# A change to a kernel

A Trainium2 kernel in raw Bass. Each change is traced through the code before it is run; then its result is given, and at the end why.

## The inputs

From the reference program:

~~~python
kernel_name = 'mk_adaln_ffn_d2_seqx_r4_64c977'
~~~

The reference program's inputs, by name, type and shape:

~~~text
x: float32 [64, 64, 256]
cond_1024: float32 [64, 256]
L0_cond_WQ_w: float32 [256, 1024]
L0_cond_WQ_b: float32 [1024]
L0_cond_WK_w: float32 [256, 1024]
L0_cond_WK_b: float32 [1024]
L0_cond_WV_w: float32 [256, 1024]
L0_cond_WV_b: float32 [1024]
L0_cond_WO_w: float32 [1024, 256]
L0_cond_WO_b: float32 [256]
L0_ffn_g_info: float32 [12, 2, 256]
L0_ffn_W_qkv: float32 [256, 768]
L0_ffn_W_proj: float32 [256, 256]
L0_ffn_b_proj: float32 [256]
L1_cond_Wx: float32 [256, 256]
L1_cond_Wh: float32 [256, 256]
L1_cond_b: float32 [256]
L1_ffn_router_w: float32 [256, 8]
L1_ffn_router_b: float32 [8]
L1_ffn_w1: float32 [8, 256, 1024]
L1_ffn_b1: float32 [8, 1024]
L1_ffn_w2: float32 [8, 1024, 256]
L1_ffn_b2: float32 [8, 256]
L1_ffn_ow1: float32 [256, 1024]
L1_ffn_ob1: float32 [1024]
L1_ffn_ow2: float32 [1024, 256]
L1_ffn_ob2: float32 [256]
~~~

## The kernel

This version passes the check below. Parts that the changes do not touch are left out, as marked.

~~~python
from contextlib import ExitStack
import numpy as np
import concourse.bass as bass
from concourse import mybir
ALU = mybir.AluOpType
ACT = mybir.ActivationFunctionType
F32 = mybir.dt.float32
BF16 = mybir.dt.bfloat16
U32 = mybir.dt.uint32
X = mybir.AxisListType.X
P = 128
B, L, D = 64, 64, 256
KT = D // P
PAIRS = B // 2
H0, HD0 = 16, 64
HT = H0 * HD0 // P
H1, HD1 = 16, 16
# ... lines 18 to 20 left out
NSLOT = H1 + 2
# ... lines 22 to 27 left out
def shape_constants():
    p = np.arange(P)
    ident = np.eye(P, dtype=np.float32)
    band = np.full((P, 2, W0), NEG, np.float32)
    for q in range(P):
        for head, first, extra in ((0, 1, 0), (1, 0, L)):
            for j in (q % L - 1, q % L, q % L + 1):
                if 0 <= j < L:
                    band[q, head, first + j] = 0.0
# ... lines 37 to 41 left out
    head16 = np.zeros((P, KT, H1), np.float32)
# ... lines 43 to 52 left out
    before = (b[:, None] < b[None]).astype(np.float32)
    e_minus = np.tile(np.arange(E, dtype=np.float32)[None] - E, (P, 1))
    own = (XROWS + np.arange(STEPS2)[None] * P + p[:, None]).astype(np.float32)
    parts = dict(ident=ident, band=band, head8=head8, head16=head16.reshape(P, -1), same_head=same_head,
# ... lines 57 to 62 left out
    return np.concatenate(list(parts.values()), 1), at
def bc(ap, shape):
    return ap.unsqueeze(len(ap.shape)).broadcast_to(shape)
def build(nc, t, CONST_AT):
    with ExitStack() as outer:
        def sbuf(ctx, name, shape, dt=F32):
            return ctx.enter_context(nc.sbuf_tensor(name, shape, dt))
        def sem(ctx, name):
            return ctx.enter_context(nc.semaphore(name))
        consts = sbuf(outer, "consts", [P, sum(w for _, w in CONST_AT.values())])
# ... lines 73 to 76 left out
        ident = const("ident")
        avw_d = nc.dram_tensor("avw_d", [B * H0, D], F32).ap()
# ... lines 79 to 82 left out
        fk = sbuf(outer, "fk", [P, KT, B * L])
        fv = sbuf(outer, "fv", [P, PAIRS, D])
        with ExitStack() as c:
            qgblk = sbuf(outer, "qgblk", [P, KT, H1])
            sims = sbuf(outer, "sims", [P, PAIRS, 2 * H1])
            star_pass(nc, c, sbuf, sem, t, const, ident, ident_h, consts, qgblk, fq, fk, fv, sims, avw_d, xtab_d)
        x1T = sbuf(outer, "x1T", [P, KT, L, B])
        with ExitStack() as l0:
            key_bias = sbuf(l0, "key_bias", [P, PAIRS, L], BF16)
            reg_bias = sbuf(l0, "reg_bias", [P, PAIRS, 2, L], BF16)
            with ExitStack() as c:
                classes(nc, c, sbuf, sem, const, ident, sims, key_bias, reg_bias)
            with ExitStack() as c:
                masked_pass(nc, c, sbuf, sem, t, const, ident, ident_h, fq, fk, fv, key_bias, reg_bias, x1T, x1_d)
        h_rows = fv
        room = fk[:].rearrange("p k n -> p (k n)")
        ew1 = [room[:, u * 4096:u * 4096 + 2048].rearrange("p (k n) -> p k n", k=KT) for u in range(2)]
        ew2 = [room[:, u * 4096 + 2048:u * 4096 + 4096].rearrange("p (k n) -> p k n", k=FT) for u in range(2)]
        with ExitStack() as l1:
# ... lines 102 to 104 left out
            with ExitStack() as c:
                recurrence(nc, c, sbuf, sem, t, const, ident, x1T, h_rows, logits, ytab_d,
                           ew1, ew2, eb1, e_loaded)
            with ExitStack() as c:
                experts(nc, c, sbuf, sem, t, const, ident, h_rows, logits, x1_d, xtab_d, ytab_d,
                        ew1, ew2, eb1, e_loaded)
def star_pass(nc, c, sbuf, sem, t, const, ident, ident_h, consts, qgblk, fq, fk, fv, sims, avw_d, xtab_d):
    wq = sbuf(c, "wq", [P, KT, H0 * HD0])
    wk = sbuf(c, "wk", [P, KT, H0 * HD0])
    wo = sbuf(c, "wo", [P, HT, D])
    wqkv = sbuf(c, "wqkv", [P, KT, 3 * D])
    bq, bk, bv = (sbuf(c, n, [P, HT]) for n in ("bq", "bk", "bv"))
    bo = sbuf(c, "bo", [P, KT])
    akT = sbuf(c, "akT", [P, HT, B])
    headones = const("head16").rearrange("p (t h) -> p t h", t=KT)
    band_h = sbuf(c, "band_h", [P, SPB // 2, 2 * W0], BF16)
    xrow = sbuf(c, "xrow", [P, D])
    avw = sbuf(c, "avw", [2 * H0, D])
    kblk = sbuf(c, "kblk", [P, HT, 2, 2 * (L + 1)])
    prob = sbuf(c, "prob", [P, H0, W0])
    pkey = sbuf(c, "pkey", [P, H0, L])
    acond = sbuf(c, "acond", [P, 2 * H0])
    mx, sm, aw = (sbuf(c, n, [P, H0]) for n in ("mx", "sm", "aw"))
    with ExitStack() as s:
        cond = sbuf(s, "cond", [B, D])
        condT = sbuf(s, "condT", [P, KT, B])
        avT = sbuf(s, "avT", [P, HT, B])
        wv = fk[:, :, 0:H0 * HD0]
        avw_rows = fv[0:B, 0:H0]
# ... lines 134 to 145 left out
        loads = [
# ... lines 147 to 150 left out
            (bo[:], t["L0_cond_WO_b"].rearrange("(m p) -> p m", p=P)),
            (g[:], t["L0_ffn_g_info"][0, 0].rearrange("(m p) -> p m", p=P)),
            (wk[:], t["L0_cond_WK_w"].rearrange("(k p) n -> p k n", p=P)),
            (wq[:], t["L0_cond_WQ_w"].rearrange("(k p) n -> p k n", p=P)),
            (wo[:], t["L0_cond_WO_w"].rearrange("(k p) n -> p k n", p=P)),
            (wqkv[:], t["L0_ffn_W_qkv"].rearrange("(k p) n -> p k n", p=P)),
        ]
        @block.sync
        def _(sp):
            for dst, src in loads:
                with nc.allow_non_contiguous_dma(reason="bias columns"):
                    sp.dma_start(dst, src).then_inc(loaded, 16)
# ... lines 163 to 168 left out
            sp.wait_ge(avw_done, H0 // 2)
            sp.dma_start(avw_d.rearrange("(b h) d -> b h d", h=H0), avw_rows).then_inc(avw_stored, 16)
# ... lines 171 to 173 left out
        def _(pe):
            pe.wait_ge(loaded, 16 * len(loads))
            for k in range(KT):
                m = pe.transpose(pst[:, 0, k * B:(k + 1) * B], cond[:, k * P:(k + 1) * P], ident[0:B, 0:B])
            m.then_inc(condT_ps, 1)
            pe.wait_ge(condT_done, 1)
            for w, out, ready in ((wk, psa[:, 0], ak_ps), (wv, psa[:, 1], av_ps)):
                if w is wv:
                    pe.wait_ge(wv_loaded, 16)
                for n in range(HT):
# ... lines 184 to 190 left out
            for n in range(H0 // 2):
                if n >= 2:
                    pe.wait_ge(avw_done, n - 1)
                for a in range(2):
                    m = pe.matmul(psv[:, 2 * (n % 2) + a, 0:D], avT[64 * a:64 * a + 64, n],
                                  wo[64 * a:64 * a + 64, n], start=True, stop=True)
                m.then_inc(avw_ps, 1)
        @block.vector
        def _(dve):
            dve.memset(zero[:], 0.0).then_inc(zero_set, 1)
            dve.memset(kblk[:], 0.0)
            dve.memset(acond[:], 0.0).then_inc(pad_set, 1)
            dve.wait_ge(loaded, 16 * len(loads))
            dve.tensor_copy(ident_h[:], ident)
# ... lines 205 to 210 left out
            dve.tensor_tensor(akT[:], psa[:, 0].rearrange("p (m b) -> p m b", b=B), bc(bk[:], [P, HT, B]),
                              ALU.add).then_inc(ak_done, 1)
            dve.wait_ge(av_ps, 1)
            dve.tensor_tensor(avT[:], psa[:, 1].rearrange("p (m b) -> p m b", b=B), bc(bv[:], [P, HT, B]),
# ... lines 215 to 220 left out
            dve.tensor_tensor(qgblk[:], headones, bc(gn[:], [P, KT, H1]), ALU.mult)
            for n in range(H0 // 2):
# ... lines 223 to 226 left out
            act.wait_ge(gs_ps, 1)
            act.activation(gn[:], pst[:, 1, 0:KT], ACT.Sqrt).then_inc(gs_root, 1)
    with ExitStack() as s:
        xT = sbuf(s, "xT", [P, KT, P])
        qT = sbuf(s, "qT", [P, HT, P])
        vblk = sbuf(s, "vblk", [P, HT, 2, P])
        probT = sbuf(s, "probT", [P, HT, P])
        acondT = sbuf(s, "acondT", [2 * H0, P])
        attT = sbuf(s, "attT", [P, HT, P])
        yT = sbuf(s, "yT", [P, KT, P])
        qs = sbuf(s, "qs", [P, KT, P])
        qq = sbuf(s, "qq", [P, KT, P])
        score = s.enter_context(nc.psum_tensor("score", [P, 4, 512], F32))
        bank = [s.enter_context(nc.psum_tensor(f"bank{n}", [P, 512], F32)) for n in range(4)]
        names = ("x_loaded avw_loaded xT_ps xT_done q_ps q_done k_ps k_done ak_set s_ps max_done sub_done exp_done "
                 "sum_done inv_done prob_done aw_done acond_done pT_ps pT_done aT_ps aT_done att_ps att_done y_ps y_done "
                 "f_ps fq_done fk_done qq_done fv_ps fv_done v_ps v_done sim_ps sim_done fq_kept")
        S = {n: sem(s, "a_" + n) for n in names.split()}
        block = s.enter_context(nc.Block())
        s4 = score[:].rearrange("p n c -> p (n c)")
        def slots(half):
            return score[:, 2 * half:2 * half + 2, 0:SPB * W0].rearrange("p n (s w) -> p n s w", w=W0)
        def half_of(ap, half):
            return ap[:, 8 * half:8 * half + 8]
        def prob4(half):
            return prob[:, 8 * half:8 * half + 8].rearrange("p (n s) w -> p n s w", s=SPB)
        @block.sync
        def _(sp):
            def load(i, first=False):
                if not first:
                    sp.wait_ge(S["xT_ps"], i)
                sp.dma_start(xrow[:], t["x"][bass.ds(i * 2, 2)].rearrange("b l d -> (b l) d")).then_inc(S["x_loaded"], 16)
                if not first:
                    sp.wait_ge(S["y_ps"], i)
                sp.dma_start(avw[:], avw_d[bass.ds(i * 2 * H0, 2 * H0)]).then_inc(S["avw_loaded"], 16)
# ... lines 262 to 294 stand in the diff
                for half in range(2):
# ... lines 296 to 335 stand in the diff
                for p in range(HT):
# ... lines 337 to 417 stand in the diff
            def softmax(i):
                for half in range(2):
                    dve.wait_ge(S["s_ps"], i * 2 + half + 1)
                    dve.tensor_reduce(half_of(mx, half).rearrange("p (n s) -> p n s", s=SPB), slots(half), X,
                                      ALU.max).then_inc(S["max_done"], 1)
                    dve.wait_ge(S["max_done"], i * 2 + half + 1)
                    dve.wait_ge(S["acond_done"], i)
                    dve.tensor_tensor(prob4(half), slots(half),
                                      bc(half_of(mx, half).rearrange("p (n s) -> p n s", s=SPB), [P, 2, SPB, W0]),
                                      ALU.subtract).then_inc(S["sub_done"], 1)
                for half in range(2):
                    dve.wait_ge(S["exp_done"], i * 2 + half + 1)
                    dve.tensor_reduce(half_of(sm, half), prob[:, 8 * half:8 * half + 8], X, ALU.add).then_inc(S["sum_done"], 1)
                    dve.wait_ge(S["sum_done"], i * 2 + half + 1)
                    dve.reciprocal(half_of(sm, half), half_of(sm, half)).then_inc(S["inv_done"], 1)
# ... lines 433 to 439 stand in the diff
                bias_out(i + 1)
                softmax(i + 1)
                sim_out(i)
            sim_out(PAIRS - 1)
        @block.scalar
# ... lines 445 to 464 stand in the diff
                    act.wait_ge(S["sub_done"], i * 2 + half + 1)
                    act.activation(prob[:, 8 * half:8 * half + 8], prob[:, 8 * half:8 * half + 8], ACT.Exp,
                                   scale=HD0 ** -0.5).then_inc(S["exp_done"], 1)
            def masked_out(i):
# ... lines 469 to 498 stand in the diff
        def _(pool):
            def condition_keys(i, first=False):
                if not first:
                    pool.wait_ge(S["v_ps"], i * 4)
                for a in range(2):
                    m = pool.tensor_tensor(kblk[:, :, :, a * (2 * L + 1)], akT[:, :, bass.ds(i * 2, 2)],
                                           bc(upper_lower[a].broadcast_to([P, HT]), [P, HT, 2]), ALU.mult)
                m.then_inc(S["ak_set"], 1)
            def normalise(i):
                for half in range(2):
                    pool.wait_ge(S["inv_done"], i * 2 + half + 1)
                    pool.wait_ge(S["pT_ps"], i * 2)
                    for a in range(2):
                        heads = slice(8 * half + a, 8 * half + 8, 2)
                        m = pool.tensor_tensor(pkey[:, heads], prob[:, heads, 1 - a:1 - a + L], bc(sm[:, heads], [P, 4, L]), ALU.mult)
                    m.then_inc(S["prob_done"], 1)
                pool.wait_ge(S["aT_ps"], i)
                for a in range(2):
                    m = pool.tensor_tensor(aw[:, a::2], prob[:, a::2, a * L], sm[:, a::2], ALU.mult)
                m.then_inc(S["aw_done"], 1)
                pool.wait_ge(S["aw_done"], i + 1)
                for q in range(2):
                    m = pool.tensor_tensor(acond[:, q * H0:(q + 1) * H0], aw[:], upper_lower[q].broadcast_to([P, H0]), ALU.mult)
                m.then_inc(S["acond_done"], 1)
            def keep_q(i):
                pool.wait_ge(S["fq_done"], i + 1)
                pool.tensor_copy(fq[:, :, bass.ds(i * P, P)], qs[:]).then_inc(S["fq_kept"], 1)
            condition_keys(0, True)
            normalise(0)
            with pool.Fori(0, PAIRS - 1) as i:
                condition_keys(i + 1)
                normalise(i + 1)
                keep_q(i)
            keep_q(PAIRS - 1)
def classes(nc, c, sbuf, sem, const, ident, sims, key_bias, reg_bias):
    n16 = [P, PAIRS, H1]
# ... lines 535 to 549 left out
    step = sem(c, "c_step")
    block = c.enter_context(nc.Block())
    @block.scalar
    def _(act):
        act.activation(root[:], sims[:, :, H1:2 * H1], ACT.Sqrt).then_inc(rooted, 1)
    @block.tensor
    def _(pe):
        pe.wait_ge(ext_done, 1)
        pe.transpose(ps_s[0:2, 0:P], ext[:], ident).then_inc(extT_ps, 1)
# ... lines 559 to 572 left out
    def _(dve):
        done = 0
        def then(ins):
            nonlocal done
            done += 1
            ins.then_inc(step, 1)
            dve.wait_ge(step, done)
# ... lines 580 to 588 left out
        then(dve.tensor_tensor(root[:], sims[:, :, 0:H1], inv[:], ALU.mult))
        then(dve.tensor_reduce(low[:], root[:], X, ALU.add))
        then(dve.tensor_scalar(sim[:], low[:], 1.0 / H1, None, ALU.mult))
# ... lines 592 to 597 left out
        dve.tensor_tensor(endrow[:], ident[0:2, 0:2], ends[:].broadcast_to([2, 2]), ALU.mult).then_inc(end_set, 1)
# ... lines 599 to 620 left out
def masked_pass(nc, c, sbuf, sem, t, const, ident, ident_h, fq, fk, fv, key_bias, reg_bias, x1T, x1_d):
    wp = sbuf(c, "wp", [P, KT, D])
    bp = sbuf(c, "bp", [P, D])
    xrow = sbuf(c, "mxrow", [P, D])
# ... lines 625 to 631 left out
    kblk = sbuf(c, "mkblk", [P, KT, 2, 8, L])
    vblk = sbuf(c, "mvblk", [P, 2, 8, 2 * HD1])
    prob = sbuf(c, "mprob", [P, NSLOT, L])
    probT = sbuf(c, "mprobT", [P, NSLOT // 2, P])
# ... lines 636 to 644 left out
    names = ("w_loaded x_loaded stored pads q_set k_set v_set mask_set rq_set kblk_set vblk_set s_ps max_done sub_done exp_done "
             "sum_done inv_done prob_done pT_ps pT_done o_ps o_done r_ps rmul_done rsum_done radd_done reg_done "
             "xb_done x_ps x1_done x1T_ps x1T_done")
    S = {n: sem(c, "m_" + n) for n in names.split()}
# ... lines 649 to 652 left out
    def _(sp):
        sp.dma_start(wp[:], t["L0_ffn_W_proj"].rearrange("(k p) n -> p k n", p=P)).then_inc(S["w_loaded"], 16)
        sp.dma_start(bp[:], t["L0_ffn_b_proj"].partition_broadcast(P)).then_inc(S["w_loaded"], 16)
        def step(i):
            sp.wait_ge(S["xb_done"], i)
            sp.dma_start(xrow[:], t["x"][bass.ds(i * 2, 2)].rearrange("b l d -> (b l) d")).then_inc(S["x_loaded"], 16)
            sp.wait_ge(S["x1_done"], i + 1)
            sp.dma_start(x1_d[bass.ds(i * 2, 2)].rearrange("b l d -> (b l) d"), x1[:]).then_inc(S["stored"], 16)
        step(0)
        with sp.Fori(1, PAIRS) as i:
            step(i)
        sp.wait_ge(S["stored"], 16 * PAIRS)
    @block.gpsimd
    def _(pool):
        def stage(i):
            pool.wait_ge(S["s_ps"], i)
            pool.tensor_copy(q[:], fq[:, :, bass.ds(i * P, P)]).then_inc(S["q_set"], 1)
            pool.tensor_copy(kb[:], fk[:, :, bass.ds(i * P, P)]).then_inc(S["k_set"], 1)
            pool.tensor_copy(mask[:, 0:L], key_bias[:, bass.ds(i, 1)].rearrange("p a b -> p (a b)"))
            pool.tensor_copy(mask[:, L:], reg_bias[:, bass.ds(i, 1)].rearrange("p a q b -> p (a q b)")).then_inc(S["mask_set"], 1)
# ... lines 673 to 679 left out
            for s in range(2):
                m = pool.tensor_tensor(kblk[:, 1, s], bc(head8, [P, 8, L]),
                                       kb[:, 1, s * L:(s + 1) * L].unsqueeze(1).broadcast_to([P, 8, L]), ALU.mult)
            m.then_inc(S["kblk_set"], 1)
        def stage_v(i):
            pool.wait_ge(S["r_ps"], i)
            pool.tensor_copy(v[:], fv[:, bass.ds(i, 1)].rearrange("p a b -> p (a b)")).then_inc(S["v_set"], 1)
# ... lines 687 to 689 left out
        def residual(i):
            pool.wait_ge(S["x_loaded"], i * 16 + 16)
            pool.wait_ge(S["x1_done"], i)
            pool.tensor_tensor(xb[:], xrow[:], bp[:], ALU.add).then_inc(S["xb_done"], 1)
        pool.memset(rq[:], 0.0).then_inc(S["pads"], 1)
        pool.memset(vblk[:], 0.0).then_inc(S["pads"], 1)
# ... lines 696 to 699 left out
        def step(i):
            normalise(i)
            stage(i + 1)
            residual(i)
            stage_v(i + 1)
        step(0)
        with pool.Fori(1, PAIRS - 1) as i:
            step(i)
# ... lines 708 to 710 left out
    def _(pe):
        def scores(i):
            pe.wait_ge(S["mask_set"], i + 1)
            pe.wait_ge(S["sub_done"], i)
            for n in range(2):
                pe.matmul(score[:, n], ident_h[:], mask[:, 0:L].unsqueeze(1).broadcast_to([P, 8, L]), start=True, stop=True)
            pe.matmul(score[:, 2, 0:2 * L], ident_h[:], mask[:, L:], start=True, stop=True)
            pe.wait_ge(S["rq_set"], i + 1)
            for k in range(KT):
                for s in range(2):
                    pe.matmul(score[64 * k:64 * k + 64, 2, s * L:(s + 1) * L], rq[:, k, s], kb[:, k, s * L:(s + 1) * L],
                              start=False, stop=True, skip_group_check=True)
            pe.wait_ge(S["kblk_set"], i * 2 + 2)
            for k in range(KT):
                for s in range(2):
                    m = pe.matmul(score[64 * s:64 * s + 64, k], q[:, k, s * L:(s + 1) * L],
                                  kblk[:, k, s].rearrange("p h n -> p (h n)"), start=False, stop=True, skip_group_check=True)
            m.then_inc(S["s_ps"], 1)
        def transposed(i):
# ... lines 730 to 732 left out
            for n in range(NSLOT // 2):
# ... lines 734 to 736 left out
                m = pe.transpose(out[:, (n % 4) * P:(n % 4 + 1) * P], prob[:, 2 * n:2 * n + 2].rearrange("p a k -> p (a k)"), ident)
                if n in (3, 7, 8):
                    m.then_inc(S["pT_ps"], 1)
        def weigh(i):
            pe.wait_ge(S["pT_done"], i * 3 + 3)
            pe.wait_ge(S["vblk_set"], i + 1)
            pe.wait_ge(S["o_done"], i)
            for s in range(2):
                for p in range(8):
                    r = 32 * (p % 4)
                    m = pe.matmul(po[r:r + 32, (p // 4) * P + s * L:(p // 4) * P + (s + 1) * L], vblk[:, s, p],
                                  probT[:, p, s * L:(s + 1) * L], start=True, stop=True, tile_position=(0, r))
            m.then_inc(S["o_ps"], 1)
            for k in range(KT):
                for s in range(2):
                    out = (pr[:, 0:KT * L], pt[0][:, 0:KT * L])[s]
                    m = pe.matmul(out[:, k * L:(k + 1) * L], v[64 * s:64 * s + 64, k * P:(k + 1) * P],
                                  probT[64 * s:64 * s + 64, 8, k * L:(k + 1) * L], start=True, stop=True)
# ... lines 755 to 760 left out
        def turned(i):
            pe.wait_ge(S["x1_done"], i + 1)
            for k in range(KT):
                m = pe.transpose(pt[1][:, k * P:(k + 1) * P], x1[:, k * P:(k + 1) * P], ident)
            m.then_inc(S["x1T_ps"], 1)
        pe.wait_ge(S["w_loaded"], 32)
        scores(0)
        def step(i):
            transposed(i)
            weigh(i)
            scores(i + 1)
            projected(i)
            turned(i)
        step(0)
        with pe.Fori(1, PAIRS - 1) as i:
            step(i)
# ... lines 777 to 781 left out
    def _(dve):
        def blocks(i):
            dve.wait_ge(S["k_set"], i + 1)
            for s in range(2):
                m = dve.tensor_tensor(kblk[:, 0, s], bc(head8, [P, 8, L]),
                                      kb[:, 0, s * L:(s + 1) * L].unsqueeze(1).broadcast_to([P, 8, L]), ALU.mult)
            m.then_inc(S["kblk_set"], 1)
        def softmax_top(i):
# ... lines 790 to 792 left out
            dve.tensor_tensor(prob[:], sflat, bc(mx[:], [P, NSLOT, L]), ALU.subtract).then_inc(S["sub_done"], 1)
# ... lines 794 to 798 left out
        def registers(i):
            dve.wait_ge(S["r_ps"], i + 1)
            for s, src in enumerate((pr[:, 0:KT * L], pt[0][:, 0:KT * L])):
                for k in range(KT):
                    m = dve.tensor_tensor(regh[:, 2 * k + s], src[:, k * L:k * L + 8 * REG].rearrange("p (h r) -> p h r", r=REG),
# ... lines 804 to 823 left out
        def step(i):
            blocks(i + 1)
            registers(i)
            softmax_top(i + 1)
            residual(i)
            softmax_sum(i + 1)
        step(0)
        with dve.Fori(1, PAIRS - 1) as i:
            step(i)
# ... lines 833 to 835 left out
    def _(act):
        def exps(i):
            act.wait_ge(S["sub_done"], i + 1)
            act.activation(prob[:], prob[:], ACT.Exp, scale=HD1 ** -0.5).then_inc(S["exp_done"], 1)
        def values(i):
            act.wait_ge(S["v_set"], i + 1)
            for s in range(2):
                src = v[64 * s:64 * s + 64].rearrange("p (n a d) -> p n a d", a=2, d=HD1)
                for a in range(2):
                    m = act.copy(vblk[64 * a:64 * a + 64, s, :, a * HD1:(a + 1) * HD1], src[:, :, a])
            m.then_inc(S["vblk_set"], 1)
        def weights(i):
            for n in range(3):
                act.wait_ge(S["pT_ps"], i * 3 + n + 1)
                w = 4 if n < 2 else 1
                act.copy(probT[:, 4 * n:4 * n + w].rearrange("p m n -> p (m n)"),
                         (pt[0], pt[1], px)[n][:, 0:w * P]).then_inc(S["pT_done"], 1)
        def out(i):
            act.wait_ge(S["o_ps"], i + 1)
            act.wait_ge(S["x_ps"], i)
            act.copy(oT[:].rearrange("p k n -> p (k n)"), po[:, 0:KT * P]).then_inc(S["o_done"], 1)
        def turned(i):
            act.wait_ge(S["x1T_ps"], i + 1)
            for k in range(KT):
                m = act.copy(x1T[:, k, :, bass.ds(i * 2, 2)].rearrange("p t s -> p s t"),
# ... lines 861 to 863 left out
        exps(0)
        def step(i):
            values(i)
            weights(i)
            out(i)
            exps(i + 1)
            turned(i)
        step(0)
        with act.Fori(1, PAIRS - 1) as i:
            step(i)
        values(PAIRS - 1)
        weights(PAIRS - 1)
        out(PAIRS - 1)
        turned(PAIRS - 1)
def recurrence(nc, c, sbuf, sem, t, const, ident, x1T, h_rows, logits, ytab_d, ew1, ew2, eb1, e_loaded):
# ... lines 879 to 889 left out
    py = c.enter_context(nc.psum_tensor("py", [P, 512], F32))
    pr = c.enter_context(nc.psum_tensor("prow", [P, 512], F32))
    names = ("loaded condT_ps h0_done h_ps h_done hid_ps hid_done y_ps y_done stored row_ps row_done logit_ps logit_done")
    S = {n: sem(c, "r_" + n) for n in names.split()}
# ... lines 894 to 896 left out
    def _(sp):
# ... lines 898 to 907 left out
        for dst, src in loads:
            with nc.allow_non_contiguous_dma(reason="bias columns"):
                sp.dma_start(dst, src).then_inc(S["loaded"], 16)
        for e in range(2):
            load_expert(nc, sp, t, e, ew1[e], ew2[e], eb1[e], e_loaded[e])
        with sp.Fori(0, STEPS2) as j:
            sp.wait_ge(S["y_done"], j + 1)
            sp.dma_start(ytok[bass.ds(j, 1)].rearrange("a p d -> p (a d)"), y[:]).then_inc(S["stored"], 16)
        sp.wait_ge(S["stored"], 16 * STEPS2)
    @block.tensor
    def _(pe):
        def inputs(j, u):
            for m in range(KT):
                for k in range(KT):
                    pe.matmul(ph[u][m][:, 0:P], wx[:, k, m * P:(m + 1) * P],
                              x1T[:, k, bass.ds(j * 2, 2)].rearrange("p t b -> p (t b)"),
                              start=(k == 0), stop=(k == KT - 1), skip_group_check=True)
        def step(j, u, par, first=False):
            src, o = (h[1 - u], B) if par == 0 else (h[u], 0)
            if first:
                pe.wait_ge(S["h0_done"], 1)
            else:
                pe.wait_ge(S["h_done"], j * 4 + 2 * par)
            for k in range(KT):
                for m in range(KT):
                    ins = pe.matmul(ph[u][m][:, par * B:(par + 1) * B], wh[:, k, m * P:(m + 1) * P], src[:, k, o:o + B],
                                    start=False, stop=True, skip_group_check=True)
                    if k == KT - 1:
                        ins.then_inc(S["h_ps"], 1)
# ... lines 937 to 946 left out
        def rows_and_logits(j, u):
            pe.wait_ge(S["row_done"], j)
            for k in range(KT):
                m = pe.transpose(pr[:, k * P:(k + 1) * P], h[u][:, k], ident)
            m.then_inc(S["row_ps"], 1)
            pe.wait_ge(S["logit_done"], j)
            pe.wait_ge(S["y_done"], j)
# ... lines 954 to 956 left out
        def mlp_down(j):
# ... lines 958 to 961 left out
            m.then_inc(S["y_ps"], 1)
        pe.wait_ge(S["loaded"], 160)
        for k in range(KT):
            m = pe.transpose(py[:, k * B:(k + 1) * B], cond[:, k * P:(k + 1) * P], ident[0:B, 0:B])
        m.then_inc(S["condT_ps"], 1)
        inputs(0, 0)
        step(0, 0, 0, True)
        step(0, 0, 1)
        def pair(j, u):
            inputs(j, u)
            step(j, u, 0)
            mlp_up(j - 1, 1 - u)
            step(j, u, 1)
# ... lines 975 to 977 left out
        with pe.Fori(1, STEPS2 // 2) as n:
# ... lines 979 to 984 left out
    def _(act):
        act.wait_ge(S["condT_ps"], 1)
        act.copy(h[1][:, :, B:], py[:, 0:KT * B].rearrange("p (k b) -> p k b", b=B)).then_inc(S["h0_done"], 1)
        with act.Fori(0, STEPS2 // 2) as n:
            for u in range(2):
                for par in range(2):
                    for m in range(KT):
                        act.wait_ge(S["h_ps"], n * 8 + (4 * u + 2 * par + m + 1))
                        act.activation(h[u][:, m, par * B:(par + 1) * B], ph[u][m][:, par * B:(par + 1) * B], ACT.Tanh,
                                       bias=b[:, m:m + 1]).then_inc(S["h_done"], 1)
    @block.vector
    def _(dve):
        dve.wait_ge(S["loaded"], 160)
        def two_steps(j):
# ... lines 999 to 1005 left out
            dve.tensor_copy(h_rows[:, bass.ds(j, 1)].rearrange("p a d -> p (a d)"), pr[:, 0:D]).then_inc(S["row_done"], 1)
            dve.wait_ge(S["logit_ps"], j + 1)
            dve.tensor_tensor(logits[:, bass.ds(j, 1)].rearrange("p a e -> p (a e)"), py[:, 0:E], rbias[:],
                              ALU.add).then_inc(S["logit_done"], 1)
            dve.wait_ge(S["y_ps"], j + 1)
            dve.wait_ge(S["stored"], j * 16)
            dve.tensor_tensor(y[:], py[:, 0:D], ob2[:], ALU.add).then_inc(S["y_done"], 1)
        two_steps(0)
        with dve.Fori(1, STEPS2) as j:
            two_steps(j)
def load_expert(nc, eng, t, e, w1, w2, b1, loaded):
    eng.dma_start(w1, t["L1_ffn_w1"][bass.ds(e, 1)].rearrange("a (k p) n -> p (a k) n", p=P)).then_inc(loaded, 16)
    eng.dma_start(w2, t["L1_ffn_w2"][bass.ds(e, 1)].rearrange("a (k p) n -> p (a k) n", p=P)).then_inc(loaded, 16)
    with nc.allow_non_contiguous_dma(reason="bias columns"):
        eng.dma_start(b1[:], t["L1_ffn_b1"][bass.ds(e, 1)].rearrange("a (m p) -> p (a m)", p=P)).then_inc(loaded, 16)
def experts(nc, c, sbuf, sem, t, const, ident, h_rows, logits, x1_d, xtab_d, ytab_d, ew1, ew2, eb1, e_loaded):
# ... lines 1022 to 1036 left out
    names = "b2_loaded hot_done rank_ps idx_done scattered xT_ps xT_done hid_ps hid_act hid_dve y_ps y_done"
    S = {n: sem(c, "e_" + n) for n in names.split()}
    step = sem(c, "e_step")
    x_loaded = [sem(c, f"e_x_loaded{u}") for u in range(2)]
# ... lines 1041 to 1047 left out
    def by_parity(ap, g, par):
        return ap.rearrange("b (j r) d -> b j r d", r=2)[:, bass.ds(g * 4, 4), par]
    @block.sync
    def _(sp):
# ... lines 1052 to 1054 left out
        def load_rows(e, u):
            sp.dma_start(xe[u][:, 0:2], xtab_d[bass.ds(e * CAP, 2 * P)].rearrange("(n p) d -> p n d", p=P)).then_inc(x_loaded[u], 16)
            sp.dma_start(xe[u][0:64, 2], xtab_d[bass.ds(e * CAP + 2 * P, 64)]).then_inc(x_loaded[u], 16)
        def store(e, u):
            sp.wait_ge(S["y_done"], e * 3 + 3)
            sp.dma_start(ytab_d[bass.ds(e * CAP, 2 * P)].rearrange("(n p) d -> p n d", p=P), ye[u][:, 0:2]).then_inc(y_stored[u], 16)
            sp.dma_start(ytab_d[bass.ds(e * CAP + 2 * P, 64)], ye[u][0:64, 2]).then_inc(y_stored[u], 16)
# ... lines 1062 to 1066 left out
        with sp.Fori(0, E // 2 - 1) as n:
# ... lines 1068 to 1074 left out
        with sp.Fori(0, GROUPS // 2 - 1) as n:
# ... lines 1076 to 1090 left out
    def _(pool):
        pool.wait_ge(S["idx_done"], 1)
        for j in range(STEPS2):
            pool.indirect_dma_start(xtab_d, bass.IndirectOffsetOnAxis(idx[:, j:j + 1], 0), h_rows[:, j], None).then_inc(S["scattered"], 16)
        for u in range(2):
            pool.wait_ge(y_stored[u], 32 * E // 2)
        for g in range(GROUPS):
            u = g % 2
            pool.wait_ge(out_stored[u], g // 2 * 32)
            for i in range(4):
                pool.indirect_dma_start(got[u][:, i], None, ytab_d,
                                        bass.IndirectOffsetOnAxis(idx[:, g * 4 + i:g * 4 + i + 1], 0)).then_inc(gathered[u], 16)
    @block.tensor
    def _(pe):
# ... lines 1105 to 1111 left out
        def turn(e, n, u):
            pe.wait_ge(x_loaded[u], n * 32 + 32)
            pe.wait_ge(S["xT_done"], e)
            for k in range(KT):
                for i, (o, w) in enumerate(CAPT):
                    m = pe.transpose(pxT[:, k, o:o + w], xe[u][0:w, i, k * P:(k + 1) * P], ident[0:w, 0:w])
            m.then_inc(S["xT_ps"], 1)
        def up(e, n, u):
            pe.wait_ge(S["xT_done"], e + 1)
# ... lines 1121 to 1126 left out
        def down(e, u):
            pe.wait_ge(S["hid_act"], e * 4 + 4)
            pe.wait_ge(S["hid_dve"], e * 4 + 4)
            for i, (o, w) in enumerate(CAPT):
                pe.wait_ge(S["y_done"], e * 3 + max(i - 1, 0))
                for f in range(FT):
                    m = pe.matmul(pyo[0 if i != 1 else 1][0:w, 0:D], hT[:, f, o:o + w], ew2[u][:, f], start=(f == 0), stop=(f == FT - 1))
                m.then_inc(S["y_ps"], 1)
# ... lines 1135 to 1141 left out
        with pe.Fori(1, E // 2 - 1) as n:
# ... lines 1143 to 1149 left out
    def _(act):
        def two(n):
            for u in range(2):
                e = n * 2 + u
                act.wait_ge(S["xT_ps"], e + 1)
                act.wait_ge(S["hid_ps"], e * FT)
                act.copy(xeT[:], pxT[:, :, 0:CAP]).then_inc(S["xT_done"], 1)
                for f in range(0, FT, 2):
                    act.wait_ge(S["hid_ps"], e * FT + (f + 1))
                    act.activation(hT[:, f], phid[f % 4][:, 0:CAP], ACT.Relu, bias=eb1[u][:, f:f + 1]).then_inc(S["hid_act"], 1)
        two(0)
        with act.Fori(1, E // 2) as n:
            two(n)
    @block.vector
    def _(dve):
        done = 0
        def then(ins):
            nonlocal done
            done += 1
            ins.then_inc(step, 1)
            dve.wait_ge(step, done)
# ... lines 1171 to 1190 left out
        def two(n):
            for u in range(2):
# ... lines 1193 to 1196 left out
                for i, (o, w) in enumerate(CAPT):
                    dve.wait_ge(S["y_ps"], e * 3 + (i + 1))
                    dve.wait_ge(y_stored[u], n * 32)
                    dve.tensor_tensor(ye[u][0:w, i], pyo[0 if i != 1 else 1][0:w, 0:D],
                                      b2[0:w, bass.ds(e, 1)].rearrange("p a d -> p (a d)"), ALU.add).then_inc(S["y_done"], 1)
        two(0)
        with dve.Fori(1, E // 2) as n:
            two(n)
        with dve.Fori(0, GROUPS // 2) as n:
# ... lines 1206 to 1227 left out
~~~

## The check

Each version is built for the chip and then run in the instruction-level simulator with its race detector on. The run must end, and the outputs must be finite and agree with the reference within bounds. A version can fail by a data race, a semaphore race, a deadlock, NaN or inf, wrong values, a read of memory that it has not written, or a refusal by the build. The simulator fills memory that was never written with NaN and refuses most reads of bytes that still belong to an earlier tile.

## Change 1, to the kernel above

~~~diff
--- before.py
+++ after.py
@@ -262,33 +262,40 @@
             load(0, True)
             with sp.Fori(1, PAIRS) as i:
                 load(i)
+        Q_BANK, K_BANK = (1, 3), (2, 0)
+        W_BANK, A_BANK, ATT_BANK, Y_BANK = (1, 3), 2, (1, 3), 0
+        V_BANK, F_BANK, FV_BANK, X_BANK, SIM_BANK = (2, 1, 3, 2), 0, 1, 3, 2
         @block.tensor
         def _(pe):
+            def turn_x(i):
+                pe.wait_ge(S["x_loaded"], i * 16 + 16)
+                for k in range(KT):
+                    m = pe.transpose(bank[X_BANK][:, k * P:(k + 1) * P], xrow[:, k * P:(k + 1) * P], ident)
+                m.then_inc(S["xT_ps"], 1)
             def project(i, first=False):
-                pe.wait_ge(S["x_loaded"], i * 16 + 16)
+                pe.wait_ge(S["xT_done"], i + 1)
                 if not first:
-                    pe.wait_ge(S["v_done"], i * 4)
-                for k in range(KT):
-                    m = pe.transpose(bank[2][:, k * P:(k + 1) * P], xrow[:, k * P:(k + 1) * P], ident)
-                m.then_inc(S["xT_ps"], 1)
-                if not first:
-                    pe.wait_ge(S["sim_done"], i - 1)
-                pe.wait_ge(S["xT_done"], i + 1)
+                    pe.wait_ge(S["fv_done"], i)
                 for half in range(2):
                     for n in range(4):
                         for k in range(KT):
-                            m = pe.matmul(bank[half][:, n * P:(n + 1) * P], wq[:, k, (4 * half + n) * P:(4 * half + n + 1) * P],
+                            m = pe.matmul(bank[Q_BANK[half]][:, n * P:(n + 1) * P],
+                                          wq[:, k, (4 * half + n) * P:(4 * half + n + 1) * P],
                                           xT[:, k], start=(k == 0), stop=(k == KT - 1))
                     m.then_inc(S["q_ps"], 1)
+                if not first:
+                    pe.wait_ge(S["sim_done"], i)
                 for half in range(2):
                     for n in range(4):
                         for k in range(KT):
-                            m = pe.matmul(bank[3 - half][:, n * P:(n + 1) * P], wk[:, k, (4 * half + n) * P:(4 * half + n + 1) * P],
+                            m = pe.matmul(bank[K_BANK[half]][:, n * P:(n + 1) * P],
+                                          wk[:, k, (4 * half + n) * P:(4 * half + n + 1) * P],
                                           xT[:, k], start=(k == 0), stop=(k == KT - 1))
                     m.then_inc(S["k_ps"], 1)
-            def attend(i, last=False):
+            def weights(i, last=False):
                 if last:
-                    pe.wait_ge(S["v_done"], i * 4 + 4)
+                    pe.wait_ge(S["xT_done"], i + 1)
+                    pe.wait_ge(S["fv_done"], i)
                     pe.wait_ge(S["sim_done"], i)
                 else:
                     pe.wait_ge(S["q_done"], i * 2 + 4)
@@ -296,40 +303,31 @@
                     pe.wait_ge(S["prob_done"], i * 2 + half + 1)
                     for n in range(4):
                         p = 4 * half + n
-                        m = pe.transpose(bank[half][:, n * P:(n + 1) * P], pkey[:, 2 * p:2 * p + 2].rearrange("p a k -> p (a k)"), ident)
+                        m = pe.transpose(bank[W_BANK[half]][:, n * P:(n + 1) * P],
+                                         pkey[:, 2 * p:2 * p + 2].rearrange("p a k -> p (a k)"), ident)
                     m.then_inc(S["pT_ps"], 1)
                 pe.wait_ge(S["acond_done"], i + 1)
                 if not last:
-                    pe.wait_ge(S["k_done"], i * 2 + 4)
-                pe.transpose(bank[3][0:2 * H0, 0:P], acond[:], ident).then_inc(S["aT_ps"], 1)
+                    pe.wait_ge(S["k_done"], i * 2 + 3)
+                pe.transpose(bank[A_BANK][0:2 * H0, 0:P], acond[:], ident).then_inc(S["aT_ps"], 1)
+            def attend(i):
+                pe.wait_ge(S["v_done"], i * 4 + 4)
                 for half in range(2):
-                    pe.wait_ge(S["v_done"], i * 4 + 2 * half + 2)
                     pe.wait_ge(S["pT_done"], i * 2 + half + 1)
-                    out = bank[2] if half == 0 else bank[0]
                     for n in range(4):
                         p = 4 * half + n
                         for q in range(2):
                             for a in range(2):
-                                m = pe.matmul(out[64 * a:64 * a + 64, n * P + q * L:n * P + (q + 1) * L],
+                                m = pe.matmul(bank[ATT_BANK[half]][64 * a:64 * a + 64, n * P + q * L:n * P + (q + 1) * L],
                                               vblk[:, p, q, 64 * a:64 * a + 64], probT[:, p, q * L:(q + 1) * L],
                                               start=True, stop=True)
                     m.then_inc(S["att_ps"], 1)
-                pe.wait_ge(S["att_done"], i * 2 + 2)
-                pe.wait_ge(S["aT_done"], i + 1)
-                pe.wait_ge(S["avw_loaded"], i * 16 + 16)
-                for n in range(KT):
-                    for p in range(HT):
-                        pe.matmul(bank[1][:, n * P:(n + 1) * P], wo[:, p, n * P:(n + 1) * P], attT[:, p],
-                                  start=(p == 0), stop=False)
-                    m = pe.matmul(bank[1][:, n * P:(n + 1) * P], avw[:, n * P:(n + 1) * P], acondT[:],
-                                  start=False, stop=True)
-                m.then_inc(S["y_ps"], 1)
-            def scores(i, first=False):
-                if not first:
-                    pe.wait_ge(S["sub_done"], i * 2)
+            def mask_scores(i):
+                pe.wait_ge(S["sub_done"], i * 2)
                 for n in range(4):
                     pe.matmul(score[:, n, 0:SPB * W0], ident_h[:], band_h[:].rearrange("p n w -> p (n w)"),
                               start=True, stop=True)
+            def scores(i):
                 pe.wait_ge(S["q_done"], i * 2 + 2)
                 pe.wait_ge(S["k_done"], i * 2 + 2)
                 pe.wait_ge(S["ak_set"], i + 1)
@@ -337,81 +335,93 @@
                     for q in range(2):
                         o = (p % 2) * 2 * W0
                         out = score[64 * q:64 * q + 64, p // 2, o:o + 2 * W0].rearrange("p (s w) -> p s w", w=W0)[:, :, 0:L + 1]
-                        m = pe.matmul(out, qT[:, p, q * L:(q + 1) * L], kblk[:, p, q].rearrange("p (s w) -> p s w", s=2), start=False,
-                                      stop=True, skip_group_check=True)
+                        m = pe.matmul(out, qT[:, p, q * L:(q + 1) * L], kblk[:, p, q].rearrange("p (s w) -> p s w", s=2),
+                                      start=False, stop=True, skip_group_check=True)
                     if p % 4 == 3:
                         m.then_inc(S["s_ps"], 1)
-            def masked_qkv(i):
+            def through_wo(i):
+                pe.wait_ge(S["att_done"], i * 2 + 2)
+                pe.wait_ge(S["aT_done"], i + 1)
+                pe.wait_ge(S["avw_loaded"], i * 16 + 16)
+                for n in range(KT):
+                    for p in range(HT):
+                        pe.matmul(bank[Y_BANK][:, n * P:(n + 1) * P], wo[:, p, n * P:(n + 1) * P], attT[:, p],
+                                  start=(p == 0), stop=False)
+                    m = pe.matmul(bank[Y_BANK][:, n * P:(n + 1) * P], avw[:, n * P:(n + 1) * P], acondT[:],
+                                  start=False, stop=True)
+                m.then_inc(S["y_ps"], 1)
+            def values(i, first=False):
+                for n in range(4):
+                    if n == 3 or first:
+                        pe.wait_ge(S["v_done"], i * 4 + (1 if n == 3 else 0))
+                    for j in range(4):
+                        p, q = 2 * n + j // 2, j % 2
+                        m = pe.transpose(bank[V_BANK[n]][:, j * P:(j + 1) * P], kblk[:, p, q, 1:1 + 2 * L], ident)
+                    m.then_inc(S["v_ps"], 1)
+            def masked_qkv(i, last=False):
                 pe.wait_ge(S["y_done"], i + 1)
                 for n in range(4):
                     for k in range(KT):
-                        m = pe.matmul(bank[3][:, n * P:(n + 1) * P], wqkv[:, k, n * P:(n + 1) * P], yT[:, k],
+                        m = pe.matmul(bank[F_BANK][:, n * P:(n + 1) * P], wqkv[:, k, n * P:(n + 1) * P], yT[:, k],
                                       start=(k == 0), stop=(k == KT - 1))
                 m.then_inc(S["f_ps"], 1)
+                if not last:
+                    pe.wait_ge(S["v_done"], i * 4 + 6)
                 for k in range(KT):
-                    m = pe.matmul(bank[2][:, 0:D], yT[:, k], wqkv[:, k, 2 * D:3 * D],
+                    m = pe.matmul(bank[FV_BANK][:, 0:D], yT[:, k], wqkv[:, k, 2 * D:3 * D],
                                   start=(k == 0), stop=(k == KT - 1))
                 m.then_inc(S["fv_ps"], 1)
-            def values(i, after):
-                order = (0, 1, 3, 2)
-                for n in range(4):
-                    after(n)
-                    for j in range(4):
-                        p, q = 2 * n + j // 2, j % 2
-                        m = pe.transpose(bank[order[n]][:, j * P:(j + 1) * P], kblk[:, p, q, 1:1 + 2 * L], ident)
-                    m.then_inc(S["v_ps"], 1)
             def similarity(i, last=False):
                 pe.wait_ge(S["fq_done"], i + 1)
                 pe.wait_ge(S["qq_done"], i + 1)
-                if last:
-                    pe.wait_ge(S["att_done"], i * 2 + 2)
-                else:
-                    pe.wait_ge(S["v_done"], i * 4 + 5)
+                if not last:
+                    pe.wait_ge(S["v_done"], i * 4 + 8)
                 for o, src, w in ((0, qs, qgblk), (H1, qq, headones)):
                     for k in range(KT):
-                        m = pe.matmul(bank[0][:, o:o + H1], src[:, k], w[:, k], start=(k == 0), stop=(k == KT - 1))
+                        m = pe.matmul(bank[SIM_BANK][:, o:o + H1], src[:, k], w[:, k], start=(k == 0), stop=(k == KT - 1))
                 m.then_inc(S["sim_ps"], 1)
-            def first_values(n):
-                if n == 0:
-                    pe.wait_ge(S["q_done"], 2)
-                if n == 2:
-                    pe.wait_ge(S["k_done"], 2)
+            turn_x(0)
             project(0, True)
-            scores(0, True)
-            values(0, first_values)
-            def step(i):
-                project(i + 1)
+            mask_scores(0)
+            scores(0)
+            pe.wait_ge(S["q_done"], 2)
+            values(0, True)
+            pe.wait_ge(S["v_done"], 3)
+            turn_x(1)
+            def step(i, last=False):
+                project(i + 1, isinstance(i, int) and i == 0)
+                weights(i)
+                mask_scores(i + 1)
                 attend(i)
                 scores(i + 1)
+                through_wo(i)
+                values(i + 1)
                 masked_qkv(i)
-                def after(n):
-                    if n == 0:
-                        pe.wait_ge(S["att_done"], i * 2 + 2)
-                    if n == 1:
-                        pe.wait_ge(S["y_done"], i + 1)
-                    if n == 2:
-                        pe.wait_ge(S["fk_done"], i + 1)
-                        pe.wait_ge(S["fv_done"], i + 1)
-                values(i + 1, after)
+                if not last:
+                    pe.wait_ge(S["v_done"], i * 4 + 7)
+                    turn_x(i + 2)
                 similarity(i)
             step(0)
-            with pe.Fori(1, PAIRS - 1) as i:
+            with pe.Fori(1, PAIRS - 2) as i:
                 step(i)
-            attend(PAIRS - 1, True)
-            masked_qkv(PAIRS - 1)
+            step(PAIRS - 2, True)
+            weights(PAIRS - 1, True)
+            attend(PAIRS - 1)
+            through_wo(PAIRS - 1)
+            masked_qkv(PAIRS - 1, True)
             similarity(PAIRS - 1, True)
         @block.vector
         def _(dve):
             def bias_out(i):
                 for half in range(2):
                     dve.wait_ge(S["q_ps"], i * 2 + half + 1)
-                    dve.tensor_tensor(qT[:, 4 * half:4 * half + 4], bank[half][:].rearrange("p (m n) -> p m n", n=P),
+                    dve.tensor_tensor(qT[:, 4 * half:4 * half + 4], bank[Q_BANK[half]][:].rearrange("p (m n) -> p m n", n=P),
                                       bc(bq[:, 4 * half:4 * half + 4], [P, 4, P]), ALU.add).then_inc(S["q_done"], 1)
                 for half in range(2):
                     dve.wait_ge(S["k_ps"], i * 2 + half + 1)
                     for a in range(2):
                         r = slice(64 * a, 64 * a + 64)
-                        src = bank[3 - half][r].rearrange("p (m q n) -> p m q n", q=2, n=L)
+                        src = bank[K_BANK[half]][r].rearrange("p (m q n) -> p m q n", q=2, n=L)
                         b4 = bc(bc(bk[r, 4 * half:4 * half + 4], [64, 4, 2]), [64, 4, 2, L])
                         m = dve.tensor_tensor(kblk[r, 4 * half:4 * half + 4, :, 1 + a * L:1 + (a + 1) * L], src, b4, ALU.add)
                     m.then_inc(S["k_done"], 1)
@@ -433,7 +443,7 @@
             def sim_out(i):
                 dve.wait_ge(S["sim_ps"], i + 1)
                 dve.tensor_copy(sims[:, bass.ds(i, 1)].rearrange("p a b -> p (a b)"),
-                                bank[0][:, 0:2 * H1]).then_inc(S["sim_done"], 1)
+                                bank[SIM_BANK][:, 0:2 * H1]).then_inc(S["sim_done"], 1)
             bias_out(0)
             softmax(0)
             with dve.Fori(0, PAIRS - 1) as i:
@@ -445,20 +455,22 @@
         def _(act):
             def xT_out(i):
                 act.wait_ge(S["xT_ps"], i + 1)
-                act.copy(xT[:].rearrange("p k n -> p (k n)"), bank[2][:, 0:KT * P]).then_inc(S["xT_done"], 1)
+                act.wait_ge(S["k_ps"], i * 2)
+                act.copy(xT[:].rearrange("p k n -> p (k n)"), bank[X_BANK][:, 0:KT * P]).then_inc(S["xT_done"], 1)
             def attend_out(i):
                 for half in range(2):
                     act.wait_ge(S["pT_ps"], i * 2 + half + 1)
-                    act.copy(probT[:, 4 * half:4 * half + 4].rearrange("p m n -> p (m n)"), bank[half][:]).then_inc(S["pT_done"], 1)
+                    act.copy(probT[:, 4 * half:4 * half + 4].rearrange("p m n -> p (m n)"), bank[W_BANK[half]][:]).then_inc(S["pT_done"], 1)
                 act.wait_ge(S["aT_ps"], i + 1)
-                act.copy(acondT[:], bank[3][0:2 * H0, 0:P]).then_inc(S["aT_done"], 1)
+                act.copy(acondT[:], bank[A_BANK][0:2 * H0, 0:P]).then_inc(S["aT_done"], 1)
                 for half in range(2):
                     act.wait_ge(S["att_ps"], i * 2 + half + 1)
                     act.copy(attT[:, 4 * half:4 * half + 4].rearrange("p m n -> p (m n)"),
-                             bank[2 if half == 0 else 0][:]).then_inc(S["att_done"], 1)
+                             bank[ATT_BANK[half]][:]).then_inc(S["att_done"], 1)
+            def y_out(i):
                 act.wait_ge(S["y_ps"], i + 1)
                 for n in range(KT):
-                    m = act.activation(yT[:, n], bank[1][:, n * P:(n + 1) * P], ACT.Identity, bias=bo[:, n:n + 1])
+                    m = act.activation(yT[:, n], bank[Y_BANK][:, n * P:(n + 1) * P], ACT.Identity, bias=bo[:, n:n + 1])
                 m.then_inc(S["y_done"], 1)
             def exps(i):
                 for half in range(2):
@@ -469,30 +481,34 @@
                 act.wait_ge(S["f_ps"], i + 1)
                 act.wait_ge(S["fq_kept"], i)
                 act.wait_ge(S["sim_ps"], i)
-                qp = bank[3][:, 0:KT * P].rearrange("p (k n) -> p k n", n=P)
+                qp = bank[F_BANK][:, 0:KT * P].rearrange("p (k n) -> p k n", n=P)
                 act.copy(qs[:], qp).then_inc(S["fq_done"], 1)
                 act.activation(qq[:], qp, ACT.Square).then_inc(S["qq_done"], 1)
-                act.copy(fk[:, :, bass.ds(i * P, P)], bank[3][:, KT * P:].rearrange("p (k n) -> p k n", n=P)).then_inc(S["fk_done"], 1)
+                act.copy(fk[:, :, bass.ds(i * P, P)], bank[F_BANK][:, KT * P:].rearrange("p (k n) -> p k n", n=P)).then_inc(S["fk_done"], 1)
                 act.wait_ge(S["fv_ps"], i + 1)
-                act.copy(fv[:, bass.ds(i, 1)].rearrange("p a b -> p (a b)"), bank[2][:, 0:D]).then_inc(S["fv_done"], 1)
+                act.copy(fv[:, bass.ds(i, 1)].rearrange("p a b -> p (a b)"), bank[FV_BANK][:, 0:D]).then_inc(S["fv_done"], 1)
             def values_out(i):
-                order = (0, 1, 3, 2)
                 for n in range(4):
                     act.wait_ge(S["v_ps"], i * 4 + n + 1)
-                    act.copy(vblk[:, 2 * n:2 * n + 2].rearrange("p m q n -> p (m q n)"), bank[order[n]][:]).then_inc(S["v_done"], 1)
+                    act.copy(vblk[:, 2 * n:2 * n + 2].rearrange("p m q n -> p (m q n)"), bank[V_BANK[n]][:]).then_inc(S["v_done"], 1)
             xT_out(0)
             exps(0)
             values_out(0)
-            def step(i):
-                xT_out(i + 1)
+            xT_out(1)
+            def step(i, last=False):
                 attend_out(i)
+                exps(i + 1)
+                y_out(i)
+                values_out(i + 1)
                 masked_out(i)
-                exps(i + 1)
-                values_out(i + 1)
+                if not last:
+                    xT_out(i + 2)
             step(0)
-            with act.Fori(1, PAIRS - 1) as i:
+            with act.Fori(1, PAIRS - 2) as i:
                 step(i)
+            step(PAIRS - 2, True)
             attend_out(PAIRS - 1)
+            y_out(PAIRS - 1)
             masked_out(PAIRS - 1)
         upper_lower = [const("same_seq")[:, 64 * q:64 * q + 1] for q in range(2)]
         @block.gpsimd
~~~

### Trace

1. The diff, hunk by hunk.
   - Bank tables: Q (1,3), K (2,0), W (1,3), A 2, ATT (1,3), Y 0, V (2,1,3,2), F 0, FV 1, X 3, SIM 2.
   - PE `turn_x` is split from `project`. `project` now waits on `xT_done`, `fv_done` and `sim_done`.
   - PE `attend` is split into `weights`, `attend` and `through_wo`. `scores` gives up its mask part to `mask_scores`.
   - `values` and `masked_qkv` get new waits on `v_done`. `similarity` waits for `v_done` i*4+8.
   - The PE order per step becomes project(i+1), weights(i), mask_scores(i+1), attend(i), scores(i+1), through_wo(i), values(i+1), masked_qkv(i), turn_x(i+2), similarity(i).
   - DVE: only the bank indices change.
   - ACT: `xT_out` gains a wait on `k_ps`, `y_out` is split off, and the step order becomes attend_out(i), exps(i+1), y_out(i), values_out(i+1), masked_out(i), xT_out(i+2).
   - Loops run 1 to PAIRS-2 (PAIRS = 32), with `step(PAIRS - 2, True)` peeled.

2. Prologue banks. `turn_x(0)` writes bank 3, and ACT copies it to `xT` (`xT_done` 1). `project(0, True)` waits for `xT_done` 1, then writes banks 1, 3, 2, 0. `scores(0)` waits for `q_done` 2 and `k_done` 2, so all four banks have been read before `values(0, True)` writes 2, 1, 3. Does the second use of bank 2 at n=3 overlap the copy of n=0? `pe.wait_ge(S["v_done"], i * 4 + (1 if n == 3 else 0))` gives 1, which closes it. `turn_x(1)` reuses bank 3 after `v_done` 3, the copy of n=2.

3. Does `xT_out(1)` overwrite `xT` under project(0)? `act.wait_ge(S["k_ps"], i * 2)` is 2 and K is the last use of `xT` in project(0). It closes.

4. SP side. load(1) waits for `xT_ps` 1 and fetches `xrow`, so `turn_x(1)` gets `x_loaded` 32. SP then waits for `y_ps` 1, and only afterwards fetches the row for `turn_x(2)`. That turn stands after `through_wo(0)` on PE, so there is no cycle. Each wait takes the full 16 of a single outstanding load, as the Trainium skill's page on DMA demands.

5. Step 0, PE. `project(i + 1, isinstance(i, int) and i == 0)` is project(1, True): it waits only for `xT_done` 2. ACT reaches `xT_out(1)` after all of `values_out(0)`, and the PSUM page of the Trainium skill calls the ScalarE queue strict FIFO; in any case `turn_x(1)` came after `v_done` 3. The fourth V copy (bank 2) is queued before xT_out(1), whose completion is signalled, and K of project(1) comes after. Banks are free. `weights(0)` waits for `q_done` 4 (banks 1, 3) and `k_done` 3 (bank 2).

6. Rest of step 0. `mask_scores(1)` waits for `sub_done` 2. `attend(0)` waits for `v_done` 4 and `pT_done` 1, 2 before overwriting banks 1, 3. `scores(1)` waits for `q_done` 4, `k_done` 4 and `ak_set` 2; Pool's `condition_keys(1)` needs only `v_ps` 4, already there. `through_wo(0)` writes bank 0 after `k_done` 4, and waits for `att_done` 2 and `aT_done` 1. `values(1)` then takes 2, 1, 3 freely and bank 2 again at `v_done` 5.

7. `masked_qkv(0)`: `y_done` 1 frees bank 0, and `v_done` 6 frees bank 1. `turn_x(2)` has `v_done` 7 for bank 3, and `similarity(0)` has `v_done` 8 for bank 2. ACT runs `exps(1)` before `y_out(0)`; `exps(1)` needs `sub_done` 3, 4, which need `s_ps` from `scores(1)`, and PE issues that before it needs `y_done`. Step 0 completes. Totals then: `fv_done` 1, `sim_done` 1, `xT_done` 3.

8. Step 1, the first trip of `pe.Fori(1, PAIRS - 2)`. Here i is a loop register, so `first` is False and the call is project(2). Inside it:
   - `pe.wait_ge(S["xT_done"], i + 1)` asks for 3: met by `xT_out(2)`.
   - `pe.wait_ge(S["fv_done"], i)` asks for 2, because the parameter is already step + 1.
   
   Who supplies the second `fv_done`? Only `masked_out`, once per call: masked_out(0) gave 1. masked_out(1) waits `act.wait_ge(S["f_ps"], i + 1)`, that is 2, and `fv_ps` 2. Both come from `masked_qkv(1)`, which stands later in step 1 on the same PE queue, behind this wait. So PE waits for a count that only its own later work can bring about.

9. Could another increment raise `fv_done`? The only printed line with `then_inc(S["fv_done"], 1)` is in `masked_out`, and the semaphore is created as one of the `a_` names of this block. ACT in step 1 stands in `attend_out(1)` at `pT_ps` 3, which `weights(1)` would produce after project(2). No other route exists.

10. The same shift stands in the K half: `pe.wait_ge(S["sim_done"], i)` asks project(2) for 2, while sim_out(0) gives 1 and `similarity(1)` is last in step 1. The earlier code had `sim_done` at `i - 1`, which project(2) met with 1. `weights(31, last)` uses `fv_done` 31, right for its own index since 31 calls of masked_out precede it; the number fits there but not in `project`.

11. The other engines at that point: DVE has run sim_out(0) and waits in bias_out(2) for `q_ps` 5. Pool may finish condition_keys(2), as `v_ps` is 8, then waits in normalise(2) for `inv_done` 5, after keep_q(0) and normalise(1). SP has fetched x for 3 after `xT_ps` 3 and waits for `y_ps` 2 or later. Nobody can move PE.

12. Weighing. No bank conflict or semaphore race shows in the prologue or step 0, since each bank reuse has a count behind it. The stall in project(2) does not depend on timing: `fv_done` is 1 and 2 is demanded, with its producer behind the wait. `sim_done` would stop it again just after. The forecast is a hang in the second step of the star pass.

Verdict before the run: it deadlocks (chance of passing: 2 in 100).

### Result

The version deadlocked.

~~~text
DeadlockException: Deadlock detected!
simulate(): machine quiescent with 42 timeline(s) still parked — deadlock:
  core 0 I-1095: parked on SemWait { wait: SyncWait { sync_type: semaphore, id: 137, ant_name: Some("a_pT_ps"), wait_mode: sem_ge_reg, wait_value: None, wait_reg: Some("Activation_tmp_1092") }, receive_overhead_ns: 8 }
  core 0 I-1263: parked on SemWait { wait: SyncWait { sync_type: semaphore, id: 133, ant_name: Some("a_inv_done"), wait_mode: sem_ge_reg, wait_value: None, wait_reg: Some("Pool_tmp_1260") }, receive_overhead_ns: 8 }
  core 0 I-3512: parked on SemWait { wait: SyncWait { sync_type: semaphore, id: 143, ant_name: Some("a_y_ps"), wait_mode: sem_ge_reg, wait_value: None, wait_reg: Some("SP_SP___fori_200_i_snap_203") }, receive_overhead_ns: 0 }
  core 0 I-488: parked on SemWait { wait: SyncWait { sync_type: semaphore, id: 150, ant_name: Some("a_fv_done"), wait_mode: sem_ge_reg, wait_value: None, wait_reg: Some("PE_tmp_485") }, receive_overhead_ns: 29 }
[cut]
~~~

## Trying a fix

Step 8 of the trace found this fault, and step 10 its twin. The message shows PE's I-488 parked on `a_fv_done`, while Activation waits on `a_pT_ps`, Pool on `a_inv_done` and SP on `a_y_ps`. `project` must ask both `fv_done` and `sim_done` for `i - 1`.

~~~diff
--- before.py
+++ after.py
@@ -276,5 +276,5 @@
                 pe.wait_ge(S["xT_done"], i + 1)
                 if not first:
-                    pe.wait_ge(S["fv_done"], i)
+                    pe.wait_ge(S["fv_done"], i - 1)
                 for half in range(2):
                     for n in range(4):
@@ -285,5 +285,5 @@
                     m.then_inc(S["q_ps"], 1)
                 if not first:
-                    pe.wait_ge(S["sim_done"], i)
+                    pe.wait_ge(S["sim_done"], i - 1)
                 for half in range(2):
                     for n in range(4):
~~~

`project(2)` now asks for one `fv_done` and one `sim_done`, which `masked_out(0)` and `sim_out(0)` give. The lower counts still cover the last reads of banks 1 and 2; bank 0 was read earlier in the same `masked_out`, and bank 3 is covered by `xT_done`. The peeled `weights(31, True)` keeps its own 31. The risk is a later race or count that the stall hid; none shows in the steady or last step. Chance of passing: 91 in 100.

The patched version passed the check.

The pass confirms that the two lowered counts remove the hang and that no second fault lay behind it in the simulator; the patched version was not run on a chip. It cures the fault and gives up no part of the change. The `sim_done` edit was not run alone, so its need rests on the code. The `fv_done` wait adds no order, since `xT_done` comes later on the same ACT queue. No other place needs mending.

## Why change 1 failed

The deciding rule comes from the code: a wait cannot be met when the increments still missing, on whatever engine, depend on work that stands behind the wait on its own engine. Before the change, `project` asked for `v_done` at `i * 4` and `sim_done` at `i - 1`, counts in terms of its own pair that the previous steps had already supplied. A chip would hang too; the Trainium skill's page on debugging hangs lists unsatisfiable semaphore waits as a cause.

The trace in hindsight. The forecast was right, by the real cause. Step 8 decided it; step 9 closed the other sources of `fv_done`.

Step 11 is false in one point: "SP has fetched x for 3 after `xT_ps` 3". `load(2)` fetches pair 2 and then waits for `y_ps` 2, while PE has given 1, so `load(3)` never starts.

Step 12 says "each bank reuse has a count behind it". For bank 2 in project(1) that count is only the later ACT copy's `xT_done` 2, with no direct wait on `v_done` 4; step 5 leaned on FIFO order for this. The patched version passes without such a wait, so the check accepts that order.

To carry over. When a software pipeline is reordered and a helper is called with `i + 1`, compute each wait inside it with the shifted argument, in the first looped trip as well as the peeled steps. Then check that the increments it demands, on whatever engine they are made, do not depend on work that stands behind the wait on its own engine's queue.
